# A change to a kernel

A Trainium2 kernel in raw Bass. Each change is traced through the code before it is run; then its result is given, and at the end why.

## The inputs

From the reference program:

~~~python
kernel_name = 'mk_early_fusion_embed_d1_tok_img768_r4_2b1ecd'
~~~

The reference program's inputs, by name, type and shape:

~~~text
x: float32 [64, 3, 224, 224]
x_txt: int32 [64, 32]
L0_tok_ln_gamma: float32 [3840]
L0_tok_ln_beta: float32 [3840]
L0_tok_W: float32 [3840, 192]
L0_tok_b: float32 [192]
L0_txt_tok_table: float32 [50257, 192]
L0_txt_pos_table: float32 [16, 192]
L0_txt_carry_W: float32 [192, 192]
L0_attn_Wqkv_w: float32 [576, 192]
L0_attn_Wqkv_b: float32 [576]
L0_attn_Wproj_w: float32 [192, 192]
L0_attn_Wproj_b: float32 [192]
L0_ffn_w1: float32 [768, 192]
L0_ffn_g1: float32 [192]
L0_ffn_w2: float32 [192, 768]
L0_ffn_g2: float32 [768]
~~~

## The kernel

This version passes the check below. Parts that the changes do not touch are left out, as marked.

~~~python
# ... lines 1 to 3 stand in the diff
F32 = mybir.dt.float32
BF16 = mybir.dt.bfloat16
F16 = mybir.dt.float16
I32 = mybir.dt.int32
ALU = mybir.AluOpType
ACT = mybir.ActivationFunctionType
AX_X = mybir.AxisListType.X
IMAGES, CH, SIDE, PATCH = 64, 3, 224, 16
GRID = SIDE // PATCH
IMG_TOK, TXT_TOK, DIM = GRID * GRID, 32, 192
TOK = IMG_TOK + TXT_TOK
SHIFTS = 5
PATCH_DIM = PATCH * PATCH * SHIFTS * CH
HEADS, HD = 12, 16
HIDDEN = 4 * DIM
BASE = 16
ROWS_A = 8
TA = ROWS_A * GRID
TBI = IMG_TOK - TA
TB = TOK - TA
HALF = DIM // 2
GROUPS, PER = 3, 4
OFFS = PATCH // 2
LO, UP = CH * (PATCH + 2), 64
EDGE = CH * PATCH // OFFS
HI = UP + LO + EDGE
SK = TOK + TB
NCH = HIDDEN // 128
MAGIC16 = 1536.0
# ... lines 33 to 42 stand in the diff
C_SEL = GROUPS * TB
# ... lines 44 to 51 stand in the diff
            return ctx.enter_context(nc.sbuf_tensor(name, shape, dt))
        def sem(name):
            return ctx.enter_context(nc.semaphore(name))
        h_all = sb("h_all", [128, 2 * IMAGES * DIM])
        xpix = sb("xpix", [128, GRID * SIDE])
        side = sb("side", [128, 2, IMG_TOK])
        w_eff = sb("w_eff", [128, OFFS, DIM + 1])
        xsq = sb("xsq", [128, OFFS, IMG_TOK])
        ssq_sb = sb("ssq_sb", [128, IMG_TOK])
        cs = sb("cs", [128, DIM])
        bw = sb("bw", [128, DIM])
# ... lines 63 to 70 stand in the diff
        nmax = sb("nmax", [128, 2, 128], BF16)
        ident_b = sb("ident_b", [128, 128], BF16)
        ident_h = sb("ident_h", [128, 128], F16)
        ones = sb("ones", [128, 128])
        front_st = sb("front_st", [128, 16])
        ln_st = sb("ln_st", [128, 32])
        tok_t = sb("tok_t", [128, 2, DIM])
# ... lines 78 to 84 stand in the diff
        q_hi = [sb(f"q_hi{i}", [128, GROUPS, TOK], F16) for i in range(2)]
        q_lo = [sb(f"q_lo{i}", [128, GROUPS, TOK], F16) for i in range(2)]
        q_mix = [sb(f"q_mix{i}", [128, GROUPS, TOK], F16) for i in range(2)]
# ... lines 88 to 96 left out
        g1_b = sb("g1_b", [128, DIM])
        g2_b = sb("g2_b", [128, HIDDEN])
        w1t = sb("w1t", [128, 2, HIDDEN], F16)
        w2t = sb("w2t", [128, NCH, DIM], F16)
        isw = sb("isw", [128, 10])
        colsum = sb("colsum", [128, 3])
# ... lines 103 to 105 left out
        w_step = sb("w_step", [128, 4])
# ... lines 107 to 139 stand in the diff
        v1 = part(xpix, 384, 2 * DIM).rearrange("p (t d) -> p t d", t=2)
        q1 = part(xpix, 768, DIM).bitcast(F16).rearrange("p (t d) -> p t d", t=2)
        q1T = part(xpix, 960, 2 * TB).bitcast(F16).rearrange("p (t c k) -> p t c k", t=2, c=2)
# ... lines 143 to 145 left out
        ps = ctx.enter_context(nc.psum_tensor("ps", [128, 8, 512], F32))
        ps_tok = [ps[:, 0, 0:DIM + 1], ps[:, 0, 256:256 + DIM + 1]]
        ps_stat = ps[:, 0, 200:202]
        ps_q = ps[:, 2:4, :].rearrange("p b (s k) -> p (b s) k", s=2)[:, 0:GROUPS, 0:TOK]
        ps_o = ps_q
# ... lines 151 to 171 stand in the diff
        s_x = [sem(f"pixels_loaded{i}") for i in range(2)]
        s_side = sem("side_pixels_ready")
        s_pix = sem("even_pixels_regrouped")
        s_odd = sem("odd_pixels_regrouped")
        s_place = sem("side_pixels_placed")
        s_sq = sem("squares_ready")
        s_ssq = sem("squares_added")
        s_stat = sem("patch_stats_ready")
        s_statrd = sem("patch_stats_read")
        s_front = sem("patch_products_ready")
        s_tokrd = sem("patch_products_read")
# ... lines 183 to 232 left out
        XDMA = 5
        ADDS = 3
# ... lines 235 to 243 stand in the diff
                eng.wait_ge(s, value)
        def apart(eng):
            eng.sem_inc(s_apart[eng], 1)
# ... lines 247 to 249 left out
        def _(sp):
            sp.dma_start(consts[:, :], cf).then_inc(s_const, 16)
            sp.dma_start(cb_f, cb).then_inc(s_const, 16)
            with nc.allow_non_contiguous_dma("token ids, once"):
# ... lines 254 to 310 stand in the diff
                rows = x[bass.ds(n, 1)].rearrange("a c (h i) w -> (a c) i h w", i=PATCH)
                for c in range(CH):
                    sp.dma_start(buf[base + PATCH * c:base + PATCH * (c + 1), :, :], rows[c]).then_inc(s_x[par], 16)
                sp.dma_start(buf[base + 48:base + 51, 1:GRID, :],
                             rows[:, PATCH - 1, 0:GRID - 1, :]).then_inc(s_x[par], 16)
                sp.dma_start(buf[base + 51:base + 54, 0:GRID - 1, :],
                             rows[:, 0, 1:GRID, :]).then_inc(s_x[par], 16)
            def place_sides(m, par):
                sp.wait_ge(s_side, m + 1)
                for half, shift in ((0, 1), (1, 0)):
# ... lines 321 to 339 stand in the diff
                load_pixels(m + 2, par)
            def turn_denominators(n):
                sp.wait_ge(s_oc, OCS * (n + 1))
                for j in range(PER):
                    row = 32 * j + HD
# ... lines 345 to 351 left out
                for j in range(PER):
# ... lines 353 to 361 stand in the diff
                turn_denominators(n)
                if place:
                    place_sides(n + 4, par)
# ... lines 365 to 370 left out
                    step_images(2 * t + par, par)
# ... lines 372 to 389 stand in the diff
            for g in range(N_G):
                nc.gpsimd.indirect_dma_start(out=gath[:, g, :], out_offset=None, in_=table,
                                             in_offset=bass.IndirectOffsetOnAxis(ap=idx[:, g:g + 1], axis=0)
                                             ).then_inc(s_gath, 16)
            def sides(m, par, count):
                pool.wait_ge(s_x[par], 16 * XDMA * count)
                after(pool, s_place, 32 * m)
                rows = slice(UP * par, UP * par + CH * PATCH)
                pixels = xpix[rows, :].rearrange("p (h w) -> p h w", h=GRID)[:, :, PATCH - 1:SIDE - 1]
                apart(pool)
                nc.gpsimd.tensor_copy(side[rows, :, :].rearrange("p s (h w) -> p s h w", h=GRID)[:, :, :, 0:GRID - 1],
                                      pixels.rearrange("p h (w e) -> p e h w", e=PATCH)[:, 0:2]).then_inc(s_side, 1)
                pool.wait_ge(s_side, m + 1)
            def add_squares(m):
                pool.wait_ge(s_sq, m + 1)
                after(pool, s_stat, m)
                for k, (out_, a, b) in enumerate(((xsq[0:HI, 0:4, :], xsq[0:HI, 0:4, :], xsq[0:HI, 4:8, :]),
                                                  (xsq[0:HI, 0:2, :], xsq[0:HI, 0:2, :], xsq[0:HI, 2:4, :]),
                                                  (ssq_sb[0:HI, :], xsq[0:HI, 0, :], xsq[0:HI, 1, :]))):
                    nc.gpsimd.tensor_tensor(out_, a, b, ALU.add).then_inc(s_ssq, 1)
                    pool.wait_ge(s_ssq, ADDS * m + k + 1)
# ... lines 411 to 488 left out
        def _(dve):
            V = nc.vector
            steps = [0]
            def step(ins):
# ... lines 493 to 500 stand in the diff
            step(V.memset(ln_st[:, :], 1.0))
            step(V.memset(ff_st[:, :, :], 1.0))
            step(V.memset(gel_sum[:, :, :], 1.0))
# ... lines 504 to 608 stand in the diff
                ins.then_inc(s_vc, 1)
                dve.wait_ge(s_vc, links[1] + links[0])
            def front(m, sums_read, rows_done, before_norm):
                dve.wait_ge(s_front, m + 1)
# ... lines 613 to 626 left out
                last.then_inc(s_tokrd, 1)
                sums_read()
                dve.wait_ge(s_tokrd, m + 1)
# ... lines 630 to 687 left out
            def step_images(n, b, coming, prev=True, old=True, new=True, newer=True):
# ... lines 689 to 709 left out
                if new:
# ... lines 711 to 722 stand in the diff
                for par in range(2):
                    step_images(2 * t + par, 1 - par, t + 3)
# ... lines 725 to 730 stand in the diff
            flinks = [0, None]
# ... lines 732 to 735 left out
            def ffn_step(i, b, new=True, mid=True, last_=True, skipped=0):
# ... lines 737 to 767 left out
                if last_:
# ... lines 769 to 771 left out
                    for tile, P in enumerate((TA, TB)):
                        end = V.scalar_tensor_tensor(y[0:P, tile, :], ps[0:P, 1, tile * 256:tile * 256 + DIM],
# ... lines 774 to 813 left out
        def _(act):
            A = nc.scalar.activation
            def regroup_even(m, par, count, tile):
                act.wait_ge(s_x[par], 16 * XDMA * count)
                lo, P = ((0, TA), (TA, TBI))[tile]
                if tile == 0:
                    after(act, s_front, m - 1)
                    after(act, s_sq, m - 1)
                pixels = xpix[UP * par:UP * par + LO, :].rearrange("p (t m e) -> p e m t", m=8, e=2)[:, 0]
                A(pix[0:LO, par, :, lo:lo + P], pixels[:, :, lo:lo + P], ACT.Copy).then_inc(s_pix, 1)
# ... lines 824 to 857 left out
            def copy_maxima(m):
                act.wait_ge(s_mt, m + 1)
                after(act, s_s2, GROUPS * m)
                A(aux[:, :], bank16(1, SK, BF16), ACT.Copy).then_inc(s_aux, 1)
            def step_images(n, b, par, coming, old=True, new=True, newer=True, newest=True):
# ... lines 863 to 881 left out
                if coming is not None:
                    regroup_even(n + 4, 1 - par, coming, 0)
                if new:
# ... lines 885 to 911 stand in the diff
                for par in range(2):
# ... lines 913 to 918 stand in the diff
                P = (TA, TB)[tile]
# ... lines 920 to 922 left out
                ins = A(q2[0:P, tile, :], v2[0:P, 1 - b, tile, :], ACT.Copy, bias=MAGIC16,
                        scale=ff_st[0:P, b, 38 + tile:39 + tile])
                if tile == 1:
                    ins.then_inc(f_q2, 1)
            def ffn_step(i, b, new=True, mid=True):
# ... lines 928 to 952 left out
                if new:
                    after(act, f_var, m - 1)
                    for tile, P in enumerate((TA, TB)):
                        act.wait_ge(f_g, 2 * m + tile + 1)
                        A(gsq[0:P, tile, :], gel[0:P, 1 - b, tile, :], ACT.Square,
                          accum_out=gel_sum[0:P, 1 - b, tile:tile + 1]).then_inc(f_ssq, 1)
# ... lines 959 to 971 left out
        def _(pe):
            MM, TR = nc.tensor.matmul, nc.tensor.transpose
            def patches(m, par, first, end):
                if first == 0:
                    pe.wait_ge(s_pix, 2 * (m + 1))
                    pe.wait_ge(s_odd, 2 * (m + 1))
                    pe.wait_ge(s_place, 32 * (m + 1))
                    after(pe, s_tokrd, m)
                for i in range(first, end):
                    tile, o = i // OFFS, i % OFFS
                    lo, P = ((0, TA), (TA, TBI))[tile]
                    last = MM(ps_tok[tile][0:P, :], pix[0:HI, par, o, lo:lo + P], w_eff[0:HI, o, :],
# ... lines 984 to 1036 stand in the diff
                    last = MM(ps_stat[0:P, tile:tile + 1], ssq_sb[0:HI, lo:lo + P], ones[0:HI, 0:1],
                              start=True, stop=True)
# ... lines 1039 to 1172 left out
                    step_images(2 * t + par, 1 - par, 1 - par, t + 2 + par)
# ... lines 1174 to 1179 stand in the diff
                pe.wait_ge(f_q1, n + 1)
                after(pe, f_t1s, n)
                dst = bank16(0, 4 * TB, F16).rearrange("p (t c k) -> p t c k", t=2, c=2)
# ... lines 1183 to 1236 left out
def shape_constants():
    import numpy as np
    cf = np.zeros((128, C_F32), np.float32)
    cf[:, 0:128] = np.eye(128)
    for r in range(128):
        cf[r, 128 + r // 32 * HD + r % HD] = 1
    cf[:, C_F32 - 1] = -((np.arange(128) % 32) // HD)
    count = np.zeros((LO, 18), np.float32)
    inner = np.zeros((PATCH + 2, PATCH + 2), np.float32)
    for di, dj in ((0, 0), (0, 1), (0, -1), (1, 0), (-1, 0)):
        inner[1 + di:1 + di + PATCH, 1 + dj:1 + dj + PATCH] += 1
    for c in range(CH):
        count[PATCH * c:PATCH * (c + 1)] = inner[1:-1]
        count[48 + c] = inner[0]
        count[51 + c] = inner[-1]
    mult = np.zeros((128, OFFS), np.float32)
    for half, col in ((0, 0), (1, PATCH + 1)):
        row = UP * half + LO
        mult[UP * half:row] = count[:, 1 + half:17 + half:2]
# ... lines 1256 to 1263 stand in the diff
        sel[g::32, g, :] = 1
# ... lines 1265 to 1273 stand in the diff
    from concourse.bass_utils import run_bass_kernel_spmd
    nc = bacc.Bacc("TRN2", target_bir_lowering=False, num_devices=1)
    arrays, args = {}, []
    for name in _INS:
# ... lines 1278 to 1284 stand in the diff
    build(nc, *args)
    r = run_bass_kernel_spmd(nc, [arrays], core_ids=[0])
    return r.results[0]["out_0"]
~~~

## The check

Each version is built for the chip and then run in the instruction-level simulator with its race detector on. The run must end, and the outputs must be finite and agree with the reference within bounds. A version can fail by a data race, a semaphore race, a deadlock, NaN or inf, wrong values, a read of memory that it has not written, or a refusal by the build. The simulator fills memory that was never written with NaN and refuses most reads of bytes that still belong to an earlier tile. The race detector takes semaphore waits and drains, with what follows from them, as order. Queue order serves between TensorE's matmuls and transposes, except in the row-tile case below; on another engine it does not order a compute instruction's write after an earlier compute instruction's read, whatever the distance. It also counts as data races, when nothing orders them, two engines on one PSUM bank and 32-partition quadrant, reads included; two matmuls from different row tiles of one tiling mode into one bank and quadrant; and two Pool instructions in which different Q7 cores both read or both write the same 16 partitions, the cores being counted from each operand's start partition. A wait on an engine's compute instruction covers its earlier compute instructions. Most reads of SBUF or PSUM bytes last written under another tensor's name are refused, padding included.

## Change 1, to the kernel above

~~~diff
--- before.py
+++ after.py
@@ -1,3 +1,4 @@
+import itertools
 from contextlib import ExitStack
 import concourse.bass as bass
 from concourse import mybir
@@ -33,10 +34,12 @@
 MAGIC32 = 12582912.0
 NEG = -4.0e10
 EPS_LN, EPS_RMS = 1e-5, 1e-6
-READY1, READY2 = 35, 51
+LIMIT, ROWB, TEXT, V_SETUP = 19, 26, 29, 33
+EARLY = 4
+RAW_ROWS = 112
 N_W = HIDDEN * DIM
 MULT = 2 * OFFS
-C_F32 = 128 + 128 + MULT + 128 + 1
+C_F32 = 128 + 128 + MULT + 1
 PAIR = 2
 STEPS = HEADS // PAIR
 Q_SPAN = 32768.0
@@ -44,8 +47,8 @@
 C_MASK = C_SEL + TB
 DENS = GROUPS * TOK
 SPREAD = 18
-def build(nc, x, x_txt, gamma, beta, tok_w, tok_b, table, pos, carry, qkv_w, qkv_b,
-          proj_w, proj_b, w1, g1, w2, g2, cf, cb, out):
+def build(nc, x, x_txt, tok_b, table, g1, g2, shift_w, gam_beta, q_w, carry_t, pos_t, pos_rows, proj_w, w1_t, w2_t,
+          cf, cb, out):
     ctx = ExitStack()
     with ctx:
         def sb(name, shape, dt=F32):
@@ -63,8 +66,7 @@
         consts = sb("consts", [128, C_F32])
         ident = consts[:, 0:128]
         mult, mult_root = consts[:, 256:256 + OFFS], consts[:, 256 + OFFS:256 + MULT]
-        rev = consts[0:BASE, 256 + MULT:384 + MULT]
-        low_rows = consts[:, 384 + MULT:C_F32]
+        low_rows = consts[:, 256 + MULT:C_F32]
         maskc = sb("maskc", [128, C_MASK], BF16)
         sel = maskc[:, 0:C_SEL].rearrange("p (g k) -> p g k", g=GROUPS)
         tri = maskc[:, C_SEL:C_MASK]
@@ -78,7 +80,6 @@
         xn = sb("xn", [128, 2, DIM])
         xnT = sb("xnT", [128, 2, TOK])
         wq_pad = sb("wq_pad", [128, 2, GROUPS, 128])
-        bias_q = sb("bias_q", [128, DIM])
         pix = sb("pix", [128, 2, OFFS, IMG_TOK])
         fold = sb("fold", [128, PER * HD], F16)
         wp_pad = sb("wp_pad", [128, GROUPS, DIM])
@@ -107,33 +108,27 @@
         expo = sb("expo", [128, 4])
         def part(base, lo, n):
             return base[:, lo:lo + n]
-        W_ALL = PATCH * DIM
-        wraw = [part(h_all, i * W_ALL, W_ALL).rearrange("p (j d) -> p j d", d=DIM) for i in range(4)]
-        wraw.append(wraw[0])
-        wacc = part(h_all, 12288, 18 * DIM).rearrange("p (j d) -> p j d", d=DIM)
-        wnat = part(h_all, 15744, 30 * DIM).rearrange("p (k d) -> p k d", d=DIM)
-        w1n = part(h_all, 21504, NCH * DIM)
-        w2n = part(h_all, 22656, 2 * HIDDEN)
+        W_ALL = OFFS * DIM
+        wraw = [part(h_all, 12288 + i * W_ALL, W_ALL).rearrange("p (m d) -> p m d", d=DIM) for i in range(SHIFTS)]
+        carryT = part(h_all, 11520, 2 * DIM).rearrange("p (c k) -> p c k", c=2)
+        wqT = part(h_all, 11904, 2 * DIM).rearrange("p (c k) -> p c k", c=2)
         xsq_f = xsq[:, :, :].rearrange("p o t -> p (o t)")
-        smallw = part(xsq_f, 0, 6 * DIM).rearrange("p (k d) -> p k d", d=DIM)
-        carryT = part(xsq_f, 1152, 2 * DIM).rearrange("p (c k) -> p c k", c=2)
+        pix_f = pix[:, :, :, :].rearrange("p a o t -> p a (o t)")
+        w1n = pix_f[0:HALF, 0, 0:2 * HIDDEN]
+        w2n = pix_f[:, 1, 0:NCH * DIM]
+        wrnd = part(xsq_f, 0, 2 * HIDDEN)
         o_f = o_sb[:, :, :].rearrange("p g k -> p (g k)")
-        gam_s = part(o_f, 0, 80).rearrange("p (s j) -> p s j", s=SHIFTS)
-        beta_n = part(o_f, 80, 30)
-        posn = part(o_f, 110, DIM)
-        posT = part(o_f, 302, 4).rearrange("p (c k) -> p c k", c=2)
-        posTr = part(o_f, 306, 256).rearrange("p (c k) -> p c k", c=2)
+        gam_s = part(o_f, 0, SHIFTS * OFFS).rearrange("p (s m) -> p s m", s=SHIFTS)
+        beta_s = part(o_f, SHIFTS * OFFS, SHIFTS * OFFS).rearrange("p (s m) -> p s m", s=SHIFTS)
+        posTr = part(o_f, 80, 256).rearrange("p (c k) -> p c k", c=2)
+        posn = part(o_f, 336, DIM)
         rden_f = rden[:, :, :].rearrange("p g k -> p (g k)")
-        rowb = part(rden_f, 0, 2 * DIM)
+        rowb = part(rden_f, 0, DIM)
         posr = part(rden_f, 384, DIM)
         cb_f = part(aT[:, :, :].rearrange("p g k -> p (g k)"), DIM, C_MASK)
-        wrnd = part(h_all, W_ALL, 2 * HIDDEN)
-        wq16_1 = part(h_all, 2 * W_ALL, 576).bitcast(F16).rearrange("p (k d) -> p k d", d=DIM)
-        wq16_2 = part(h_all, 2 * W_ALL + 576, 768).bitcast(F16).rearrange("p (k d) -> p k d", d=HIDDEN)
         probs_f = probs[:, :, :, :].rearrange("p a b c -> p (a b c)")
         N_G = IMAGES * TXT_TOK // 128
         gath = part(probs_f, 0, N_G * DIM).rearrange("p (g d) -> p g d", d=DIM)
-        wpn = part(probs_f, N_G * DIM, 2 * GROUPS * 128).rearrange("p (c g k) -> p c g k", c=2, g=GROUPS)
         gel = part(probs_f, 0, 4 * HIDDEN).rearrange("p (b t d) -> p b t d", b=2, t=2)
         q2 = part(probs_f, 4 * HIDDEN, HIDDEN).bitcast(F16).rearrange("p (t d) -> p t d", t=2)
         y = part(xpix, 0, 2 * DIM).rearrange("p (t d) -> p t d", t=2)
@@ -151,21 +146,18 @@
         def bank16(b, n, dt):
             return ps[:, b, 0:n // 2].bitcast(dt)
         s_const = sem("constants_loaded")
-        s_setw = sem("setup_weights_loaded")
-        s_gam = sem("gamma_loaded")
+        s_small = sem("small_weights_loaded")
+        s_ffg = sem("ffn_gains_loaded")
+        s_gam = sem("gamma_and_beta_loaded")
         s_wsrc = [sem(f"patch_weights_loaded{i}") for i in range(SHIFTS)]
-        s_w0 = sem("first_shift_weighted")
-        s_wact = sem("side_shifts_weighted")
         s_ffw = sem("ffn_weights_loaded")
         s_abs = sem("ffn_weights_summed")
         s_beta = sem("beta_products_ready")
         s_weff = sem("patch_weights_ready")
-        s_wmove = sem("edge_weights_moved")
-        s_bw = sem("beta_and_weights_loaded")
         s_idx = sem("token_ids_loaded")
         s_gath = sem("text_rows_gathered")
-        s_text = sem("text_rows_placed")
-        s_zero = sem("buffers_filled")
+        s_text = [sem(f"text_rows_placed{i}") for i in range(2)]
+        s_late = sem("later_text_rows_ready")
         s_vset = sem("vector_setup_step")
         s_tset = sem("tensor_setup_step")
         s_pad = sem("pixels_cleared")
@@ -235,9 +227,8 @@
         MXR = 3
         OCS = 2
         V_FRONT = 5
-        COLSUM = 11
-        V_SETUP, T_SETUP = 68, 9
-        W_LOADS = [3, 3, 3, 6, 6]
+        SHIFT_ORDER = (0, 3, 4, 1, 2)
+        N_SMALL = 6
         S1_ROUNDS = [(0, 0, 3), (1, 0, 2), (1, 2, 3)]
         def after(eng, s, value):
             if not (isinstance(value, int) and value <= 0):
@@ -254,57 +245,9 @@
                 for k in range(4):
                     sp.dma_start(idx[32 * k:32 * k + 32, :],
                                  x_txt.rearrange("(g k) t -> k t g", k=4)[k]).then_inc(s_idx, 16)
-            w5 = tok_w.rearrange("(i j s c) d -> i j s c d", i=PATCH, j=PATCH, s=SHIFTS)
-            g5 = gamma.rearrange("(i j s c) -> i j s c", i=PATCH, j=PATCH, s=SHIFTS)
-            def rows_of(s, c):
-                if s < 3:
-                    return [(0, PATCH, PATCH * c)]
-                if s == 3:
-                    return [(1, PATCH, PATCH * c), (0, 1, 48 + c)]
-                return [(0, PATCH - 1, PATCH * c + 1), (PATCH - 1, PATCH, 51 + c)]
+            sp.dma_start(part(o_f, 0, 2 * SHIFTS * OFFS), gam_beta).then_inc(s_gam, 16)
             def load_shift(s):
-                for c in range(CH):
-                    for a, b, p in rows_of(s, c):
-                        sp.dma_start(wraw[s][p:p + b - a, :, :], w5[a:b, :, s, c, :]).then_inc(s_wsrc[s], 16)
-            sp.wait_ge(s_zero, 1)
-            with nc.allow_non_contiguous_dma("gamma, once"):
-                for s in range(SHIFTS):
-                    for c in range(CH):
-                        for a, b, p in rows_of(s, c):
-                            sp.dma_start(gam_s[p:p + b - a, s, :], g5[a:b, :, s, c]).then_inc(s_gam, 16)
-            sp.wait_ge(s_zero, 3)
-            for s in (0, 3, 1, 2):
-                load_shift(s)
-            sp.wait_ge(s_w0, 1)
-            load_shift(SHIFTS - 1)
-            with nc.allow_non_contiguous_dma("position rows, once"):
-                for c in range(2):
-                    sp.dma_start(posT[0:HALF, c, :],
-                                 pos[0:2, c * HALF:(c + 1) * HALF].rearrange("a k -> k a")).then_inc(s_setw, 16)
-            sp.dma_start(beta_n, beta.rearrange("(p k) -> p k", p=128)).then_inc(s_bw, 16)
-            sp.dma_start(wnat, tok_w.rearrange("(p k) d -> p k d", p=128)).then_inc(s_bw, 16)
-            sp.dma_start(w1n.rearrange("p (k d) -> p k d", d=DIM),
-                         w1.rearrange("(k p) d -> p k d", p=128)).then_inc(s_ffw, 16)
-            for c in range(2):
-                rows = slice(c * HALF, (c + 1) * HALF)
-                sp.dma_start(smallw[0:HALF, c, :], carry[rows, :]).then_inc(s_setw, 16)
-                sp.dma_start(smallw[0:HALF, 2 + c, :], qkv_w[rows, :]).then_inc(s_setw, 16)
-                sp.dma_start(smallw[0:HALF, 4 + c, :], proj_w[rows, :]).then_inc(s_setw, 16)
-                sp.dma_start(w2n[0:HALF, c * HIDDEN:(c + 1) * HIDDEN], w2[rows, :]).then_inc(s_ffw, 16)
-            sp.dma_start(rowb[0:1, 0:DIM], tok_b.rearrange("(a d) -> a d", a=1)).then_inc(s_setw, 16)
-            sp.dma_start(posn[0:BASE, :], pos).then_inc(s_setw, 16)
-            sp.dma_start(g1_b[:, :], g1.partition_broadcast(128)).then_inc(s_setw, 16)
-            sp.dma_start(g2_b[:, :], g2.partition_broadcast(128)).then_inc(s_setw, 16)
-            sp.wait_ge(s_zero, 5)
-            sp.dma_start(bias_q[HALF:HALF + 1, :], qkv_b[0:DIM].rearrange("(a d) -> a d", a=1)).then_inc(s_setw, 16)
-            for g in range(GROUPS):
-                lo = PER * HD * g
-                sp.dma_start(wq_pad[HALF:HALF + 1, 0, g, :].rearrange("p (j d) -> p j d", j=PER)[:, :, 0:HD],
-                             qkv_b[lo:lo + PER * HD].rearrange("(a j d) -> a j d", a=1, j=PER)).then_inc(s_setw, 16)
-            with nc.allow_non_contiguous_dma("the projection's bias, once"):
-                for c in range(2):
-                    sp.dma_start(wpn[0:HALF, c, 0, HD:HD + 1],
-                                 proj_b[c * HALF:(c + 1) * HALF].rearrange("(p a) -> p a", a=1)).then_inc(s_setw, 16)
+                sp.dma_start(wraw[s].rearrange("p m d -> p (m d)"), shift_w[s]).then_inc(s_wsrc[s], 16)
             def load_pixels(n, par):
                 base = UP * par
                 buf = xpix[:, :].rearrange("p (h w) -> p h w", h=GRID)
@@ -321,19 +264,25 @@
                     row = UP * half + LO
                     sp.dma_start(pix[row:row + EDGE, par, :, shift:IMG_TOK],
                                  side[UP * par:UP * par + CH * PATCH, half, 0:IMG_TOK - shift]).then_inc(s_place, 16)
-            sp.wait_ge(s_pad, 3)
+            load_shift(SHIFT_ORDER[0])
+            load_shift(SHIFT_ORDER[1])
+            sp.dma_start(wqT[0:RAW_ROWS], q_w).then_inc(s_small, 16)
+            sp.dma_start(carryT[0:HALF], carry_t).then_inc(s_small, 16)
+            sp.dma_start(posTr[0:HALF], pos_t).then_inc(s_small, 16)
+            sp.dma_start(posn, pos_rows).then_inc(s_small, 16)
+            sp.dma_start(rowb[0:1, 0:DIM], tok_b.rearrange("(a d) -> a d", a=1)).then_inc(s_small, 16)
+            sp.wait_ge(s_pad, 1)
             load_pixels(0, 0)
+            for s in SHIFT_ORDER[2:]:
+                load_shift(s)
             load_pixels(1, 1)
-            sp.wait_ge(s_weff, 1)
-            for half, col in ((0, 0), (1, PATCH + 1)):
-                row = UP * half + LO
-                sp.dma_start(w_eff[row:row + EDGE, :, 0:DIM], wacc[0:CH * PATCH, col, :]).then_inc(s_wmove, 16)
-            place_sides(0, 0)
-            place_sides(1, 1)
-            sp.wait_ge(s_vset, V_SETUP)
-            for k in range(4):
-                dst = h_all[TBI:TB, :].rearrange("p (g k t d) -> p g k t d", k=4, t=2, d=DIM)[:, :, k, 1, :]
-                sp.dma_start(dst, gath[32 * k:32 * k + 32, :, :]).then_inc(s_text, 16)
+            sp.dma_start(wp_pad[:, :, :].rearrange("p g d -> p (g d)"), proj_w).then_inc(s_small, 16)
+            sp.dma_start(g1_b[:, :], g1.partition_broadcast(128)).then_inc(s_ffg, 16)
+            sp.dma_start(g2_b[:, :], g2.partition_broadcast(128)).then_inc(s_ffg, 16)
+            def place_text(chunk, lo, hi):
+                for k in range(4):
+                    dst = h_all[TBI:TB, :].rearrange("p (g k t d) -> p g k t d", k=4, t=2, d=DIM)[:, lo:hi, k, 1, :]
+                    sp.dma_start(dst, gath[32 * k:32 * k + 32, lo:hi, :]).then_inc(s_text[chunk], 16)
             def next_pixels(m, par):
                 sp.wait_ge(s_pix, 2 * (m + 1))
                 sp.wait_ge(s_odd, 2 * (m + 1))
@@ -353,9 +302,15 @@
                     src = den_rows[SPREAD * j:SPREAD * (j + 1), :].rearrange("s k -> (s k)")
                     sp.dma_start(rden[32 * j:32 * j + 32, :, :].rearrange("p g k -> p (g k)"),
                                  src.partition_broadcast(32)).then_inc(s_sh, 16)
+            place_sides(0, 0)
             next_pixels(0, 0)
+            place_sides(1, 1)
+            sp.wait_ge(s_vset, TEXT)
+            place_text(0, 0, EARLY)
             place_sides(2, 0)
             next_pixels(1, 1)
+            sp.wait_ge(s_late, 1)
+            place_text(1, EARLY, N_G)
             place_sides(3, 1)
             next_pixels(2, 0)
             def step_images(n, par, place=True, load=True):
@@ -372,18 +327,19 @@
             step_images(IMAGES - 6, 0)
             for n in range(IMAGES - 5, IMAGES):
                 step_images(n, n % 2, place=n + 4 < IMAGES, load=False)
+                if n == IMAGES - 4:
+                    sp.wait_ge(s_front, IMAGES)
+                    sp.wait_ge(s_sq, IMAGES)
+                    sp.dma_start(w1n, w1_t).then_inc(s_ffw, 16)
+                    sp.dma_start(w2n, w2_t).then_inc(s_ffw, 16)
             with sp.Fori(0, IMAGES) as n:
                 sp.wait_ge(f_y, n + 1)
                 for tile, (lo, hi) in enumerate(((0, TA), (TA, TOK))):
                     sp.dma_start(out[bass.ds(n, 1), lo:hi, :].rearrange("a t d -> (a t) d"),
                                  y[0:hi - lo, tile, :]).then_inc(f_out, 16)
             sp.wait_ge(f_out, 32 * IMAGES)
-        N_SETW = 2 + 6 + 1 + 1 + 2 + 1 + 3 + 2
-        N_GAM = sum(W_LOADS)
         @block.gpsimd
         def _(pool):
-            for clear in (gam_s[:, :, :], wraw[0], wraw[3], wq_pad[0:HALF + 1, :, :, :], wpn):
-                nc.gpsimd.memset(clear, 0.0).then_inc(s_zero, 1)
             for clear in (xpix[:, :], side[:, :, :], pix[:, :, :, :]):
                 nc.gpsimd.memset(clear, 0.0).then_inc(s_pad, 1)
             pool.wait_ge(s_idx, 64)
@@ -493,8 +449,6 @@
                 steps[0] += 1
                 ins.then_inc(s_vset, 1)
                 dve.wait_ge(s_vset, steps[0])
-            step(V.memset(wacc[0:LO], 0.0))
-            step(V.memset(w_eff[:, :, :], 0.0))
             step(V.memset(ones[:, :], 1.0))
             step(V.memset(expo[:, :], -0.5))
             step(V.memset(front_st[:, :], 1.0))
@@ -504,105 +458,75 @@
             step(V.memset(xnT[HALF:HALF + 1, :, :], 1.0))
             step(V.memset(vaug[:, :, :, :], 1.0))
             step(V.memset(colsum[:, :], 0.0))
-            assert steps[0] == COLSUM
             step(V.memset(nmax[:, :, :], 0.0))
             dve.wait_ge(s_const, 32)
             step(V.tensor_copy(maskc[:, :], cb_f))
             step(V.tensor_copy(ident_b[:, :], ident))
             step(V.tensor_copy(ident_h[:, :], ident))
             step(V.tensor_copy(w_eff[:, :, DIM:DIM + 1], mult.unsqueeze(2)))
-            IN = CH * PATCH
-            dve.wait_ge(s_gam, 16 * N_GAM)
-            for s, rows, at in ((0, IN, 1), (3, LO, 1), (4, LO, 1), (1, IN, 0), (2, IN, 2)):
-                acc = wacc[0:rows, at:at + PATCH, :]
-                if s in (1, 2):
-                    dve.wait_ge(s_wact, s)
-                else:
-                    dve.wait_ge(s_wsrc[s], 16 * W_LOADS[s])
-                    gam = gam_s[0:rows, s, :].unsqueeze(2).to_broadcast([rows, PATCH, DIM])
-                    step(V.tensor_tensor(acc if s == 0 else wraw[s][0:rows], wraw[s][0:rows], gam, ALU.mult))
-                if s == 0:
-                    dve.sem_inc(s_w0, 1)
-                else:
-                    step(V.tensor_tensor(acc, acc, wraw[s][0:rows], ALU.add))
-            inner = wacc[0:LO, 1:17, :].rearrange("p (m e) d -> p m e d", e=2)
-            dve.sem_inc(s_weff, 1)
-            for e in range(2):
-                step(V.tensor_copy(w_eff[UP * e:UP * e + LO, :, 0:DIM], inner[:, :, e, :]))
-            dve.sem_inc(s_weff, 1)
-            dve.wait_ge(s_x[0], 16 * XDMA)
-            step(V.tensor_copy(pix[UP:UP + LO, 0, :, :],
-                               xpix[0:LO, :].rearrange("p (t m e) -> p e m t", m=8, e=2)[:, 1]))
-            dve.sem_inc(s_odd, 2)
-            dve.wait_ge(s_zero, 5)
-            dve.wait_ge(s_setw, 16 * N_SETW)
-            halves = posTr[0:HALF].rearrange("p c (k f j) -> p c k f j", k=4, f=2)
-            for f in range(2):
-                for c in range(2):
-                    step(V.tensor_copy(halves[:, c, :, f, :],
-                                       posT[0:HALF, c, 1 - f:2 - f].unsqueeze(2).to_broadcast([HALF, 4, BASE])))
-            pad = wpn[0:HALF].rearrange("p c g (j d) -> p c (g j) d", j=PER)
-            for c in range(2):
-                step(V.tensor_copy(pad[:, c, :, 0:HD],
-                                   smallw[0:HALF, 4 + c, :].rearrange("p (h d) -> p h d", d=HD)))
-            step(V.tensor_reduce(colsum[0:HALF, 2:3], smallw[0:HALF, 2:4, :].rearrange("p k d -> p (k d)"), AX_X,
+            step(V.tensor_copy(fold[:, :], consts[:, 128:128 + PER * HD]))
+            dve.wait_ge(s_gam, 16)
+            def add_shift(s):
+                dve.wait_ge(s_wsrc[s], 16)
+                for m in range(OFFS):
+                    acc = w_eff[0:HI, m, 0:DIM]
+                    if s == SHIFT_ORDER[0]:
+                        last = V.tensor_scalar(acc, wraw[s][0:HI, m, :], gam_s[0:HI, s, m:m + 1], None, ALU.mult)
+                    else:
+                        last = V.scalar_tensor_tensor(acc, wraw[s][0:HI, m, :], gam_s[0:HI, s, m:m + 1], acc,
+                                                      ALU.mult, ALU.add)
+                step(last)
+            add_shift(SHIFT_ORDER[0])
+            add_shift(SHIFT_ORDER[1])
+            dve.wait_ge(s_small, 16 * (N_SMALL - 1))
+            step(V.tensor_reduce(colsum[0:HALF + 1, 2:3], wqT[0:HALF + 1].rearrange("p c k -> p (c k)"), AX_X,
                                  ALU.add, apply_absolute_value=True))
             step(V.tensor_scalar(colsum[0:HALF, 2:3], colsum[0:HALF, 2:3], 14.0, None, ALU.mult))
-            step(V.tensor_reduce(colsum[HALF:HALF + 1, 2:3], bias_q[HALF:HALF + 1, :], AX_X,
-                                 ALU.add, apply_absolute_value=True))
-            ready1 = steps[0]
+            assert steps[0] == LIMIT, steps[0]
+            dve.wait_ge(s_x[0], 16 * XDMA)
+            dve.wait_ge(s_pad, 3)
+            V.tensor_copy(pix[UP:UP + LO, 0, :, :],
+                          xpix[0:LO, :].rearrange("p (t m e) -> p e m t", m=8, e=2)[:, 1]).then_inc(s_odd, 2)
             dve.wait_ge(s_tset, 1)
-            dve.wait_ge(s_ffw, 48)
-            step(V.tensor_scalar(isw[:, 0:2], ps[:, 7, 0:2], 1.0 / N_W, 1e-5, ALU.mult, ALU.max))
-            step(V.reciprocal(isw[:, 2:4], isw[:, 0:2]))
-            step(V.tensor_scalar(isw[:, 4:6], isw[:, 0:2], 1.0 / 127.0, None, ALU.mult))
-            for k in range(2):
-                step(V.tensor_copy(w_step[:, 2 * k:2 * k + 2], isw[:, 4 + k:5 + k].to_broadcast([128, 2])))
             step(V.tensor_scalar(isw[:, 8:9], ps[:, 7, 2:3], 1.0, None, ALU.max))
             step(V.reciprocal(isw[:, 9:10], isw[:, 8:9]))
             step(V.tensor_scalar(isw[:, 6:7], isw[:, 9:10], Q_SPAN, 64.0, ALU.mult, ALU.min))
-            step(V.reciprocal(isw[:, 8:9], isw[:, 6:7]))
-            step(V.scalar_tensor_tensor(isw[:, 7:8], isw[:, 8:9], 0.25, isw[:, 8:9], ALU.mult, ALU.mult))
-            for src, P, n, k, dst in ((w1n, 128, NCH * DIM, 2, wq16_1), (w2n, HALF, 2 * HIDDEN, 3, wq16_2)):
-                step(V.tensor_scalar(wrnd[0:P, 0:n], src[0:P], isw[0:P, k:k + 1], 1.0, ALU.mult, ALU.min))
-                step(V.tensor_scalar(wrnd[0:P, 0:n], wrnd[0:P, 0:n], -1.0, MAGIC32, ALU.max, ALU.add))
-                step(V.tensor_scalar(dst[0:P].rearrange("p k d -> p (k d)"), wrnd[0:P, 0:n], MAGIC32, None,
-                                     ALU.subtract))
-            assert (ready1, steps[0]) == (READY1, READY2), (ready1, steps[0])
-            dve.wait_ge(s_tset, 2)
-            step(V.tensor_copy(carryT[0:HALF], ps[0:HALF, 2, 0:2 * DIM].rearrange("p (c k) -> p c k", c=2)))
-            dve.wait_ge(s_tset, 3)
-            tq = ps[0:HALF, 3, 0:2 * DIM].rearrange("p (c k) -> p c k", c=2)
-            step(V.tensor_copy(fold[:, :], consts[:, 128:128 + PER * HD]))
-            for c in range(2):
-                step(V.tensor_scalar(wq_pad[0:HALF, c].rearrange("p g (j e d) -> p (g j) e d", j=PER, e=2),
-                                     tq[:, c, :].rearrange("p (h d) -> p h d", d=HD).unsqueeze(2)
-                                     .to_broadcast([HALF, HEADS, 2, HD]), isw[0:HALF, 6:7], None, ALU.mult))
-            dve.wait_ge(s_tset, 4)
-            step(V.tensor_copy(wp_pad[:, 0:2, :], ps[:, 4, 0:2 * DIM].rearrange("p (g k) -> p g k", g=2)))
-            step(V.tensor_copy(wp_pad[:, 2, :], ps[:, 5, 0:DIM]))
-            dve.wait_ge(s_tset, 5)
-            for c in range(2):
-                step(V.tensor_copy(w1t[0:HALF, c, :], bank16(6 + c, HIDDEN, F16)[0:HALF]))
-            dve.wait_ge(s_tset, 6)
-            for c in range(2):
-                step(V.tensor_copy(w2t[:, 3 * c:3 * c + 3, :],
-                                   bank16(6 + c, 3 * DIM, F16).rearrange("p (k d) -> p k d", d=DIM)))
-            dve.wait_ge(s_tset, 7)
-            step(V.tensor_copy(cs[:, :], ps[:, 2, 0:DIM]))
+            for s in SHIFT_ORDER[2:]:
+                add_shift(s)
+            dve.sem_inc(s_weff, 1)
             dve.wait_ge(s_beta, 1)
             step(V.tensor_tensor(rowb[0:1, 0:DIM], ps[0:1, 5, 256:256 + DIM], rowb[0:1, 0:DIM], ALU.add))
-            dve.wait_ge(s_tset, 8)
-            step(V.tensor_copy(posr, ps[:, 4, 0:DIM]))
+            assert steps[0] == ROWB, steps[0]
+            step(V.reciprocal(isw[:, 8:9], isw[:, 6:7]))
+            dve.wait_ge(s_tset, 2)
+            step(V.tensor_tensor(posr, ps[:, 4, 0:DIM], posn, ALU.add))
             dve.wait_ge(s_gath, 16 * N_G)
-            step(V.tensor_tensor(gath, gath, posr.unsqueeze(1).to_broadcast([128, N_G, DIM]), ALU.add))
-            dve.wait_ge(s_tset, 9)
+            step(V.tensor_tensor(gath[:, 0:EARLY, :], gath[:, 0:EARLY, :],
+                                 posr.unsqueeze(1).to_broadcast([128, EARLY, DIM]), ALU.add))
+            assert steps[0] == TEXT, steps[0]
+            step(V.scalar_tensor_tensor(isw[:, 7:8], isw[:, 8:9], 0.25, isw[:, 8:9], ALU.mult, ALU.mult))
+            for c in range(2):
+                last = V.tensor_scalar(wq_pad[0:HALF + 1, c].rearrange("p g (j e d) -> p (g j) e d", j=PER, e=2),
+                                       wqT[0:HALF + 1, c, :].rearrange("p (h d) -> p h d", d=HD).unsqueeze(2)
+                                       .to_broadcast([HALF + 1, HEADS, 2, HD]), isw[0:HALF + 1, 6:7], None, ALU.mult)
+            step(last)
+            dve.wait_ge(s_tset, 3)
+            step(V.tensor_copy(cs[:, :], ps[:, 2, 0:DIM]))
+            dve.wait_ge(s_tset, 4)
             step(V.tensor_copy(bw[:, :], ps[:, 5, 0:DIM]))
-            bias = wq_pad[HALF:HALF + 1, 0].rearrange("p g (j e d) -> p (g j) e d", j=PER, e=2)
-            for e in (1, 0):
-                step(V.tensor_scalar(bias[:, :, e, :], bias[:, :, 0, :], isw[HALF:HALF + 1, 6:7], None, ALU.mult))
-            dve.wait_ge(s_wmove, 32)
             assert steps[0] == V_SETUP, steps[0]
+            def ffn_weights():
+                dve.wait_ge(s_tset, 5)
+                step(V.tensor_scalar(isw[:, 0:2], ps[:, 0, 480:482], 1.0 / N_W, 1e-5, ALU.mult, ALU.max))
+                step(V.reciprocal(isw[:, 2:4], isw[:, 0:2]))
+                step(V.tensor_scalar(isw[:, 4:6], isw[:, 0:2], 1.0 / 127.0, None, ALU.mult))
+                for k in range(2):
+                    step(V.tensor_copy(w_step[:, 2 * k:2 * k + 2], isw[:, 4 + k:5 + k].to_broadcast([128, 2])))
+                for src, P, n, k, dst in ((w1n, HALF, 2 * HIDDEN, 2, w1t), (w2n, 128, NCH * DIM, 3, w2t)):
+                    step(V.tensor_scalar(wrnd[0:P, 0:n], src, isw[0:P, k:k + 1], 1.0, ALU.mult, ALU.min))
+                    step(V.tensor_scalar(wrnd[0:P, 0:n], wrnd[0:P, 0:n], -1.0, MAGIC32, ALU.max, ALU.add))
+                    step(V.tensor_scalar(dst[0:P].rearrange("p k d -> p (k d)"), wrnd[0:P, 0:n], MAGIC32, None,
+                                         ALU.subtract))
             links = [0, None]
             def link(ins):
                 links[0] += 1
@@ -711,12 +635,15 @@
                     maxima(n + 1, 2)
                 if coming is not None:
                     regroup_odd(n + 4, 1 - b, coming)
-            dve.wait_ge(s_text, 64)
             dve.wait_ge(s_x[1], 16 * XDMA)
             V.tensor_copy(pix[UP:UP + LO, 1, :, :],
                           xpix[UP:UP + LO, :].rearrange("p (t m e) -> p e m t", m=8, e=2)[:, 1]).then_inc(s_odd, 2)
+            dve.wait_ge(s_text[0], 64)
             step_images(-2, 1, 2, prev=False, old=False, new=False)
+            V.tensor_tensor(gath[:, EARLY:N_G, :], gath[:, EARLY:N_G, :],
+                            posr.unsqueeze(1).to_broadcast([128, N_G - EARLY, DIM]), ALU.add).then_inc(s_late, 1)
             step_images(-1, 0, 2, prev=False, old=False)
+            dve.wait_ge(s_text[1], 64)
             step_images(0, 1, 3, prev=False)
             step_images(1, 0, 3)
             with dve.Fori(1, PAIRS - 2) as t:
@@ -725,6 +652,7 @@
             step_images(IMAGES - 4, 1, None)
             step_images(IMAGES - 3, 0, None)
             step_images(IMAGES - 2, 1, None, newer=False)
+            ffn_weights()
             step_images(IMAGES - 1, 0, None, new=False, newer=False)
             step_images(IMAGES, 1, None, old=False, new=False, newer=False)
             F_LINKS = 6 + 1
@@ -885,27 +813,18 @@
                     copy_maxima(n + 1)
                 if coming is not None:
                     regroup_even(n + 4, 1 - par, coming, 1)
-            act.wait_ge(s_gam, 16 * N_GAM)
-            for s in (1, 2):
-                act.wait_ge(s_wsrc[s], 16 * W_LOADS[s])
-                for j in range(PATCH):
-                    last = A(wraw[s][0:CH * PATCH, j, :], wraw[s][0:CH * PATCH, j, :], ACT.Copy,
-                             scale=gam_s[0:CH * PATCH, s, j:j + 1])
-                last.then_inc(s_wact, 1)
-            act.wait_ge(s_ffw, 48)
-            act.wait_ge(s_vset, COLSUM)
-            spare = ps[:, 1:4, :].rearrange("p b k -> p (b k)")
-            A(spare[:, 0:NCH * DIM], w1n, ACT.Abs, accum_out=colsum[:, 0:1]).then_inc(s_abs, 1)
-            act.wait_ge(s_abs, 1)
-            A(spare[0:HALF, 0:2 * HIDDEN], w2n[0:HALF], ACT.Abs, accum_out=colsum[0:HALF, 1:2]).then_inc(s_abs, 1)
-            for par in range(2):
-                for tile in range(2):
-                    regroup_even(par, par, 1, tile)
-            act.wait_ge(s_vset, V_SETUP)
+            act.wait_ge(s_const, 32)
+            act.wait_ge(s_pad, 3)
+            for tile in range(2):
+                regroup_even(0, 0, 1, tile)
             edge_squares(0, 0)
             inner_squares(0, 0)
+            for tile in range(2):
+                regroup_even(1, 1, 1, tile)
+            act.wait_ge(s_vset, V_SETUP)
             step_images(-2, 1, 1, 2, old=False, new=False)
             step_images(-1, 0, 0, 2, old=False)
+            act.wait_ge(s_text[1], 64)
             step_images(0, 1, 1, 3)
             step_images(1, 0, 0, 3)
             with act.Fori(1, PAIRS - 2) as t:
@@ -913,6 +832,11 @@
                     step_images(2 * t + par, 1 - par, 1 - par, t + 3)
             step_images(IMAGES - 4, 1, 1, None)
             step_images(IMAGES - 3, 0, 0, None, newest=False)
+            act.wait_ge(s_ffw, 32)
+            act.wait_ge(s_ssq, ADDS * IMAGES)
+            A(wrnd[0:HALF, 0:2 * HIDDEN], w1n, ACT.Abs, accum_out=colsum[0:HALF, 0:1]).then_inc(s_abs, 1)
+            act.wait_ge(s_abs, 1)
+            A(wrnd[:, 0:NCH * DIM], w2n, ACT.Abs, accum_out=colsum[:, 1:2]).then_inc(s_abs, 1)
             step_images(IMAGES - 2, 1, 1, None, newer=False, newest=False)
             step_images(IMAGES - 1, 0, 0, None, new=False, newer=False, newest=False)
             def quantise(i, b, tile):
@@ -984,53 +908,32 @@
                               start=(o == 0), stop=(o == OFFS - 1))
                 if end == 2 * OFFS:
                     last.then_inc(s_front, 1)
-            pe.wait_ge(s_bw, 32)
-            for k in range(30):
-                last = MM(ps[0:1, 5, 256:256 + DIM], beta_n[:, k:k + 1], wnat[:, k, :], start=(k == 0), stop=(k == 29))
+            def beta_products(s):
+                pe.wait_ge(s_wsrc[s], 16)
+                for m in range(OFFS):
+                    last = MM(ps[0:1, 5, 256:256 + DIM], beta_s[0:HI, s, m:m + 1], wraw[s][0:HI, m, :],
+                              start=(s == SHIFT_ORDER[0] and m == 0), stop=(s == SHIFT_ORDER[-1] and m == OFFS - 1))
+                return last
+            pe.wait_ge(s_gam, 16)
+            beta_products(SHIFT_ORDER[0])
+            beta_products(SHIFT_ORDER[1])
+            pe.wait_ge(s_vset, LIMIT)
+            MM(ps[:, 7, 2:3], ones[:, :], colsum[:, 2:3], start=True, stop=True).then_inc(s_tset, 1)
+            for c in range(2):
+                last = MM(ps[:, 4, 0:DIM], posTr[0:HALF, c, :], carryT[0:HALF, c, :], start=(c == 0), stop=(c == 1))
+            last.then_inc(s_tset, 1)
+            for s in SHIFT_ORDER[2:]:
+                last = beta_products(s)
             last.then_inc(s_beta, 1)
-            pe.wait_ge(s_abs, 2)
-            pe.wait_ge(s_vset, READY1)
-            MM(ps[:, 7, 0:3], ones[:, :], colsum[:, :], start=True, stop=True).then_inc(s_tset, 1)
-            for k, bank in ((0, 2), (2, 3)):
-                for c in range(2):
-                    for r in range(2):
-                        last = TR(ps[0:HALF, bank, c * DIM + r * HALF:c * DIM + (r + 1) * HALF],
-                                  smallw[0:HALF, k + r, c * HALF:(c + 1) * HALF], ident[0:HALF, 0:HALF])
-                last.then_inc(s_tset, 1)
-            for g in range(GROUPS):
-                for r in range(2):
-                    lo = (g % 2) * DIM + r * HALF
-                    last = TR(ps[:, 4 + g // 2, lo:lo + HALF], wpn[0:HALF, r, g, :], ident[0:HALF, 0:HALF])
-            last.then_inc(s_tset, 1)
-            pe.wait_ge(s_weff, 2)
-            pe.wait_ge(s_wmove, 32)
-            patches(0, 0, 0, 2 * OFFS)
-            pe.wait_ge(s_vset, READY2)
-            for c in range(2):
-                dst = bank16(6 + c, HIDDEN, F16)
-                for k in range(NCH):
-                    last = TR(dst[0:HALF, 128 * k:128 * k + 128], wq16_1[:, k, c * HALF:(c + 1) * HALF],
-                              ident_h[:, :])
-            last.then_inc(s_tset, 1)
-            pe.wait_ge(s_vset, READY2 + 8)
-            for k in range(NCH):
-                dst = bank16(6 + k // 3, 3 * DIM, F16)
-                for r in range(2):
-                    lo = (k % 3) * DIM + r * HALF
-                    last = TR(dst[:, lo:lo + HALF], wq16_2[0:HALF, r, 128 * k:128 * k + 128],
-                              ident_h[0:HALF, 0:HALF])
-            last.then_inc(s_tset, 1)
-            pe.wait_ge(s_vset, READY2 + 1)
+            pe.wait_ge(s_weff, 1)
             for m in range(OFFS):
                 last = MM(ps[:, 2, 0:DIM], ones[0:HI, :], w_eff[0:HI, m, 0:DIM], start=(m == 0), stop=(m == OFFS - 1))
             last.then_inc(s_tset, 1)
-            pe.wait_ge(s_vset, READY2 + 6)
-            for c in range(2):
-                MM(ps[:, 4, 0:DIM], posTr[0:HALF, c, :], carryT[0:HALF, c, :], start=(c == 0), stop=False)
-            MM(ps[:, 4, 0:DIM], rev, posn[0:BASE, :], start=False, stop=True).then_inc(s_tset, 1)
-            pe.wait_ge(s_vset, READY2 + 12)
+            pe.wait_ge(s_vset, ROWB)
             MM(ps[:, 5, 0:DIM], ones[0:1, :], rowb[0:1, 0:DIM], start=True, stop=True).then_inc(s_tset, 1)
+            patches(0, 0, 0, 2 * OFFS)
             pe.wait_ge(s_vset, V_SETUP)
+            pe.wait_ge(s_small, 16 * N_SMALL)
             def square_turn(m):
                 pe.wait_ge(s_ssq, ADDS * (m + 1))
                 for tile, (lo, P) in enumerate(((0, TA), (TA, TBI))):
@@ -1174,6 +1077,9 @@
             step_images(IMAGES - 4, 1, 1, PAIRS)
             step_images(IMAGES - 3, 0, 0, None, newest=False)
             step_images(IMAGES - 2, 1, 1, None, newer=False, newest=False)
+            pe.wait_ge(s_abs, 2)
+            pe.wait_ge(s_tokrd, IMAGES)
+            MM(ps[:, 0, 480:482], ones[:, :], colsum[:, 0:2], start=True, stop=True).then_inc(s_tset, 1)
             step_images(IMAGES - 1, 0, 0, None, new=False, newer=False, newest=False)
             step_images(IMAGES, 1, 1, None, old=False, new=False, newer=False, newest=False)
             def turn_first(n):
@@ -1256,8 +1162,6 @@
         mult[row:row + EDGE] = count[0:CH * PATCH, col].reshape(EDGE, OFFS)
     assert (mult[:, 1:OFFS - 1] == mult[:, 1:2]).all()
     cf[:, 256:256 + MULT] = np.concatenate([mult, np.sqrt(mult)], axis=1)
-    for r in range(128):
-        cf[BASE - 1 - r % BASE, 256 + MULT + r] = 1
     cb = np.zeros((128, C_MASK), np.float32)
     sel = cb[:, 0:C_SEL].reshape(128, GROUPS, TB)
     for g in range(GROUPS):
@@ -1265,9 +1169,48 @@
     q = np.arange(TB)
     cb[0:TB, C_SEL:] = np.where(q[None, :] > q[:, None], NEG, 0)
     return cf, cb
-_INS = ['x', 'x_txt', 'L0_tok_ln_gamma', 'L0_tok_ln_beta', 'L0_tok_W', 'L0_tok_b', 'L0_txt_tok_table',
-        'L0_txt_pos_table', 'L0_txt_carry_W', 'L0_attn_Wqkv_w', 'L0_attn_Wqkv_b', 'L0_attn_Wproj_w',
-        'L0_attn_Wproj_b', 'L0_ffn_w1', 'L0_ffn_g1', 'L0_ffn_w2', 'L0_ffn_g2']
+def by_shift(rows):
+    import numpy as np
+    rows = rows.reshape(PATCH, PATCH, SHIFTS, CH, -1)
+    laid = np.zeros((SHIFTS, 128, OFFS, rows.shape[-1]), np.float32)
+    for s, (up, left) in enumerate(((0, 1), (0, 0), (0, 2), (-1, 1), (1, 1))):
+        for c, i, j in itertools.product(range(CH), range(PATCH), range(PATCH)):
+            col, row = j + left, i + up
+            if 1 <= col <= PATCH:
+                r = PATCH * c + row if 0 <= row < PATCH else (48 if row < 0 else 51) + c
+                laid[s, UP * ((col - 1) % 2) + r, (col - 1) // 2] = rows[i, j, s, c]
+            else:
+                r = PATCH * c + i
+                laid[s, (UP if col else 0) + LO + r // OFFS, r % OFFS] = rows[i, j, s, c]
+    return laid
+def lay_out(inputs):
+    import numpy as np
+    given = {k: np.asarray(v, np.float32) for k, v in inputs.items() if k not in ("x", "x_txt")}
+    pos, proj = given["L0_txt_pos_table"], given["L0_attn_Wproj_w"]
+    qkv_w, qkv_b = given["L0_attn_Wqkv_w"], given["L0_attn_Wqkv_b"]
+    def turned(w, n):
+        return w.T.reshape(-1, n, w.shape[0]).transpose(1, 0, 2)
+    gam, beta = (by_shift(given["L0_tok_ln_" + k][:, None])[..., 0].transpose(1, 0, 2) for k in ("gamma", "beta"))
+    q_w = np.zeros((RAW_ROWS, 2, DIM), np.float32)
+    q_w[0:HALF] = turned(qkv_w[0:DIM], HALF)
+    q_w[HALF, 0] = qkv_b[0:DIM]
+    proj_w = np.zeros((PER, 32, GROUPS, DIM), np.float32)
+    proj_w[:, 0:HD] = proj.T.reshape(GROUPS, PER, HD, DIM).transpose(1, 2, 0, 3)
+    proj_w[0, HD, 0] = given["L0_attn_Wproj_b"]
+    digit = np.arange(128) % 32 // BASE
+    laid = {
+        "shift_w": by_shift(given["L0_tok_W"]).reshape(SHIFTS, 128, OFFS * DIM),
+        "gam_beta": np.stack([gam, beta], axis=1).reshape(128, 2 * SHIFTS * OFFS),
+        "q_w": q_w,
+        "carry_t": turned(given["L0_txt_carry_W"], HALF),
+        "pos_t": turned(pos[1 - digit], HALF),
+        "pos_rows": pos[BASE - 1 - np.arange(128) % BASE],
+        "proj_w": proj_w.reshape(128, GROUPS * DIM),
+        "w1_t": turned(given["L0_ffn_w1"], HALF).reshape(HALF, 2 * HIDDEN),
+        "w2_t": turned(given["L0_ffn_w2"], 128).reshape(128, NCH * DIM),
+    }
+    return {k: np.ascontiguousarray(v) for k, v in laid.items()}
+_INS = ['x', 'x_txt', 'L0_tok_b', 'L0_txt_tok_table', 'L0_ffn_g1', 'L0_ffn_g2']
 def kernel(**inputs):
     import numpy as np
     import concourse.bacc as bacc
@@ -1278,7 +1221,8 @@
         a = np.ascontiguousarray(inputs[name])
         arrays["in_" + name] = a
         args.append(nc.dram_tensor("in_" + name, a.shape, mybir.dt.from_np(a.dtype), kind="ExternalInput").ap())
-    for name, a in zip(("const_f", "const_b"), shape_constants()):
+    cf, cb = shape_constants()
+    for name, a in [*lay_out(inputs).items(), ("const_f", cf), ("const_b", cb)]:
         arrays[name] = a
         args.append(nc.dram_tensor(name, a.shape, F32, kind="ExternalInput").ap())
     args.append(nc.dram_tensor("out_0", (IMAGES, TOK, DIM), F32, kind="ExternalOutput").ap())
~~~

### Trace

1. The hunks, in order.
- Constants: LIMIT, ROWB, TEXT and V_SETUP replace the READY counts; `rev` leaves `consts`.
- Views: wraw, carryT and wqT move into h_all from column 11520 up; w1n and w2n go onto pix, wrnd onto xsq, gam_s, beta_s, posTr and posn onto o_sb, rowb and posr onto rden.
- Semaphores: s_small and s_ffg are new, s_text becomes two, s_late is new; s_setw, s_bw, s_zero, s_w0, s_wact and s_wmove go.
- SP: host-laid weights are loaded whole; text placement is split in two chunks; w1n and w2n load near the end of the image loop.
- Pool: the five s_zero memsets go.
- DVE: setup is rewritten around `add_shift`; `ffn_weights` moves late.
- ACT: the sums of w1 and w2 move late, into wrnd.
- PE: beta products run by shift in bank 5; the late column sum goes to bank 0 columns 480:482.
- Host: `by_shift` and `lay_out` are new.

2. Do the step constants match? Memsets: ones, expo, front_st, ln_st, ff_st, gel_sum, xnT, vaug, colsum, nmax make 10. maskc, ident_b, ident_h, the mult column and fold make 15. Two `add_shift` calls make 17, the reduce and the scale 19, which is LIMIT. Three isw steps and three shifts make 25, rowb 26, which is ROWB. Reciprocal, posr and the early gath add reach 29, which is TEXT. isw 7:8, wq_pad, cs and bw reach 33, which is V_SETUP. All asserts hold.

3. Is w_eff read unwritten now that its memset is gone? HI = 64 + 54 + 6 = 124. The first shift writes `w_eff[0:HI, m, 0:DIM]` for m = 0..7 with a plain multiply, and the mult copy writes column DIM on 128 rows. Both matmul uses read 0:HI. Rows 60 to 63 are zero in `laid`. Later shifts follow `step(last)`, whose wait covers the earlier m. Closed by the first shift's `tensor_scalar`.

4. Do the overlays in h_all clash? wraw spans 12288 to 12288 + 5·1536 = 19968, carryT 11520 to 11904, wqT 11904 to 12288. Chunk 0 of the text writes images 0..15, so columns below 16·384 = 6144. Chunk 1 waits for s_late, which DVE raises after its setup; that setup waited on s_beta and s_tset 2, so PE's reads are over. This closes at `sp.wait_ge(s_late, 1)`.

5. Are the new shapes legal? q_w is (112, 2, 192) into `wqT[0:RAW_ROWS]`. pos_t gives (96, 2, 128) for `posTr[0:HALF]`. Row 96 of wqT holds the bias and a zero. wq_pad takes 12·2·16 = 384 = 3·128 columns. w1n takes 1536 and w2n 1152 of pix's 8·196 = 1568 per parity. wrnd's 1536 fits xsq's 1568. These agree.

6. Which increments can meet the first s_small wait? Writers: wqT, carryT, posTr, posn and rowb, 16 each, then proj_w, also `.then_inc(s_small, 16)`. DVE has `dve.wait_ge(s_small, 16 * (N_SMALL - 1))`, which is 80, while the total is 96. Is proj_w held back until the first five have landed? Between rowb and proj_w, SP executes `sp.wait_ge(s_pad, 1)`, `load_pixels(0, 0)`, three `load_shift` calls and `load_pixels(1, 1)`. The s_pad increment is the Pool memset of xpix, which depends on no s_small load. `load_pixels` is printed through and contains no wait; `load_shift` is a single DMA.

7. So all six may be in flight together. The Trainium skill's DMA page says that completion is not FIFO per issuing engine, and that a wait below the total of two in-flight DMAs on one semaphore can be met by the later one's early engine completions. For example, proj_w's 16 with four of the first five makes 80, leaving wqT or rowb unlanded. DVE then does `tensor_reduce(... wqT[0:HALF + 1] ...)`. The wait can be met by different sets of increments: a semaphore race. PE's later `16 * N_SMALL` wait takes all six and is sound.

8. Do other partial waits exist? s_text is split, 64 on each. Each s_wsrc has one DMA, s_gam one, s_ffw two waited at 32. s_place is raised by images in turn, and Pool's `after(pool, s_place, 32 * m)` holds side m until earlier placements land. s_x advances only after `next_pixels` waits for the readers. These close; s_small stands alone.

9. Who waits for s_ffg? `g1_b` and `g2_b` are loaded with `.then_inc(s_ffg, 16)`. The name is new in this diff, so unchanged omitted lines cannot use it, and no added line waits on it. Formerly `dve.wait_ge(s_setw, 16 * N_SETW)` covered both loads. The reads of g1_b and g2_b stand in left-out ffn lines; any such read has no wait on the gains' load. If nothing else orders them, this is a second fault, a data race, but it is met only in the feed-forward pass after 64 images.

10. Do the late waits cycle? SP waits for s_front and s_sq at 64 after step 60 and then loads w1n and w2n. ACT waits for s_ffw 32 after step 61, PE waits for s_abs 2 after step 62, DVE waits for s_tset 5 after step 62. SP's condition concerns image 63, whose patches are pipelined four images ahead of the attention, so ACT's work at step 61 does not precede it. No cycle shows in the printed lines.

11. Is the late column sum clean? colsum was cleared, so rows 96 to 127 of column 0 are zero. ACT's writes are waited by s_abs. The matmul in bank 0 follows `pe.wait_ge(s_tokrd, IMAGES)`; other bank-0 readers are in left-out lines, so this stays partly unseen.

12. Weighing. The s_small wait at 80 is met in setup, with a sixth unordered increment on the same semaphore on every schedule the code permits. The missing s_ffg wait comes much later. The forecast is a semaphore race first, with the gains as the next most likely report.

Verdict before the run: it fails with a semaphore race (chance of passing: 9 in 100).

### Result

The version failed with a semaphore race.

~~~text
SemaphoreRace: DVE (I-1023) waits for semaphore $101 small_weights_loaded >= 80, which can be met by SP (I-61) (incremented it to 16), SP (I-62) (incremented it to 32), SP (I-63) (incremented it to 48), SP (I-64) (incremented it to 64), SP (I-65) (incremented it to 80) and also by SP (I-62) (incremented it to 32), SP (I-63) (incremented it to 48), SP (I-64) (incremented it to 64), SP (I-65) (incremented it to 80), SP (I-80) (incremented it to 96): on hardware the wait may pass after either.
~~~

## Trying a fix

Steps 6 and 7 found this: I-61 to I-65 are the first five `s_small` loads, I-80 is `proj_w`, and DVE's I-1023 waits for 80 of 96. `proj_w` gets its own semaphore; step 9's gains get an `s_ffg` wait.

~~~diff
--- before.py
+++ after.py
@@ -148,4 +148,5 @@
         s_const = sem("constants_loaded")
         s_small = sem("small_weights_loaded")
+        s_proj = sem("projection_weights_loaded")
         s_ffg = sem("ffn_gains_loaded")
         s_gam = sem("gamma_and_beta_loaded")
@@ -229,5 +230,5 @@
         V_FRONT = 5
         SHIFT_ORDER = (0, 3, 4, 1, 2)
-        N_SMALL = 6
+        N_SMALL = 5
         S1_ROUNDS = [(0, 0, 3), (1, 0, 2), (1, 2, 3)]
         def after(eng, s, value):
@@ -277,5 +278,5 @@
                 load_shift(s)
             load_pixels(1, 1)
-            sp.dma_start(wp_pad[:, :, :].rearrange("p g d -> p (g d)"), proj_w).then_inc(s_small, 16)
+            sp.dma_start(wp_pad[:, :, :].rearrange("p g d -> p (g d)"), proj_w).then_inc(s_proj, 16)
             sp.dma_start(g1_b[:, :], g1.partition_broadcast(128)).then_inc(s_ffg, 16)
             sp.dma_start(g2_b[:, :], g2.partition_broadcast(128)).then_inc(s_ffg, 16)
@@ -479,5 +480,5 @@
             add_shift(SHIFT_ORDER[0])
             add_shift(SHIFT_ORDER[1])
-            dve.wait_ge(s_small, 16 * (N_SMALL - 1))
+            dve.wait_ge(s_small, 16 * N_SMALL)
             step(V.tensor_reduce(colsum[0:HALF + 1, 2:3], wqT[0:HALF + 1].rearrange("p c k -> p (c k)"), AX_X,
                                  ALU.add, apply_absolute_value=True))
@@ -514,4 +515,5 @@
             step(V.tensor_copy(cs[:, :], ps[:, 2, 0:DIM]))
             dve.wait_ge(s_tset, 4)
+            dve.wait_ge(s_ffg, 32)
             step(V.tensor_copy(bw[:, :], ps[:, 5, 0:DIM]))
             assert steps[0] == V_SETUP, steps[0]
@@ -934,5 +936,5 @@
             patches(0, 0, 0, 2 * OFFS)
             pe.wait_ge(s_vset, V_SETUP)
-            pe.wait_ge(s_small, 16 * N_SMALL)
+            pe.wait_ge(s_proj, 16)
             def square_turn(m):
                 pe.wait_ge(s_ssq, ADDS * (m + 1))
~~~

`s_small` now totals 80, all of it waited for, and `s_proj` has one load and one wait of 16. DVE takes both gains before its last setup step, so waits on `V_SETUP` carry them. SP issues these loads after only `s_pad`, which closes no cycle, and no step count moves. The main remaining risk is a hidden fault in the late bank 0 sum or in the overlays, whose other users are partly left out. Chance of passing: 77 in 100.

The patched version passed the check.

The run confirms the patched version in the simulator; it was not run on a chip. Giving `proj_w` its own `s_proj` cures the fault, and the change's early wait for the first five loads is kept. `dve.wait_ge(s_ffg, 32)` was not tested alone, and the gains' reads stand in left-out lines. The head of `ffn_weights()` is another likely place for that wait.

## Why change 1 failed

The Trainium skill's DMA page gives the rule: completion is not FIFO per issuing engine, and a later DMA's early engine completions can fill a count that an earlier DMA has not finished. A chip could therefore read stale weights; this was not run on one. Before the change `dve.wait_ge(s_setw, 16 * N_SETW)` took every increment of its semaphore, so no partial set of loads could meet it.

The trace in hindsight. The forecast was right, by the true cause: steps 6 and 7 decided it. The constants of step 2, 19, 26, 29 and 33, recount correctly.

Step 9's possible second fault, gains loaded on `s_ffg` with no wait, was not reported, and no run tested it alone. The patched version adds `dve.wait_ge(s_ffg, 32)` before the last setup step. The reads of the gains are in left-out lines.

Step 10's "pipelined four images ahead" is printed for `regroup_even(n + 4, ...)`; for the patches it is not, and the printed calls point to three. `patches(0, 0, 0, 2 * OFFS)` stands before step -2, the last PE step without `newest=False` is `IMAGES - 4`, and the count `t + 2 + par` fits image `n + 3`. Image 63 then falls at step 60, still before step 61, so the step's conclusion stands. Step 11 rested on such lines too. The patched version keeps those late sums and their waits, which settles both doubts for the simulator.

To carry over. When loads are regrouped onto one DMA semaphore, add up every increment that can be in flight at a wait: a wait for less than that total does not say which loads have landed, so give loads needed at a different time their own semaphore, or order them after the wait or after the landing of the loads that it counts. Check also that each new semaphore has a wait.
